# A change to a kernel

A Trainium2 kernel in raw Bass. Each change is traced through the code before it is run; then its result is given, and at the end why.

## The inputs

From the reference program:

~~~python
kernel_name = 'mk_macaron_d2_jaxref_r8_ed6a13'
~~~

The reference program's inputs, by name, type and shape:

~~~text
L0_attn_x: float32 [4, 256, 256]
L0_attn_Wq: float32 [2048, 256]
L0_attn_Wk: float32 [512, 256]
L0_attn_Wv: float32 [512, 256]
L0_attn_Wo: float32 [256, 2048]
L0_ffn_w_gate_up: float32 [2048, 256]
L0_ffn_w_down: float32 [256, 1024]
L1_attn_W_qkv: float32 [768, 256]
L1_attn_W_o: float32 [256, 256]
L1_ffn_gate_w: float32 [8, 256]
L1_ffn_w_gate: float32 [8, 256, 176]
L1_ffn_w_up: float32 [8, 256, 176]
L1_ffn_w_down: float32 [8, 176, 256]
L1_ffn_sw_gate: float32 [256, 704]
L1_ffn_sw_up: float32 [256, 704]
L1_ffn_sw_down: float32 [704, 256]
L1_ffn_shared_gate_w: float32 [256, 1]
~~~

## The kernel

This version passes the check below. Parts that the changes do not touch are left out, as marked.

~~~python
import math
from contextlib import ExitStack
import concourse.bass as bass
from concourse import mybir
P = 128
D = 256
KD = D // P
NB = 4
S = 256
TOK = NB * S
TT = TOK // P
HALF = TOK // 2
TPH = HALF // P
UPH = 2
INTER = 1024
JF = INTER // P
E, I_EXP, I_SH = 8, 176, 704
JM = -(-(E * I_EXP + I_SH) // P)
# ... lines 19 to 25 left out
H1, DH1 = 16, 16
SC1 = DH1 ** -0.5
VC1 = DH1 + 1
NG1 = H1
BLK1 = 3
EPS = 1e-5
SX = 2.0 ** 6
SW = 2.0 ** 10
SH = 2.0 ** 5
SQ = 2.0 ** 4
SP = 2.0 ** 10
SR = 2.0 ** 8
A_N, B_N, C_N, D_N = GLU + D, 4 * D, GLU, D
F32, F16, BF16 = mybir.dt.float32, mybir.dt.float16, mybir.dt.bfloat16
# ... lines 40 to 43 left out
def macaron(nc, x_in, wa_in, wb_in, wc_in, wd_in, wg_in, rope0_in, rope1_in, mask_in, idf_in,
            tri_in, sel_in, out):
    ds = bass.ds
    ctx = ExitStack()
    with ctx:
# ... lines 49 to 52 left out
        WA = sb("WA", [P, A_N * (JF + 1)], F32)
        WB = sb("WB", [P, B_N * (JF + 1)], F32)
# ... lines 55 to 59 left out
        WD16 = WB[:, 0:D_N * 8].bitcast(F16).rearrange("p (c s n) -> p c s n", c=8, s=2)
# ... lines 61 to 63 left out
        XT = sb("XT", [P, 2, KD, TOK], F16)
# ... lines 65 to 69 left out
        T1 = sb("T1", [P, 2, HALF], F32)
        T2 = sb("T2", [P, 2, HALF], F32)
        T3 = sb("T3", [P, HALF], F32)
        NK0 = 2 * KV0 * HALF
        KVR = sb("KVR", [P, NK0 + 2 * TT * KV0 * P], F16)
        KT0 = KVR[:, 0:NK0].rearrange("p (s g t) -> p s g t", s=2, g=KV0)
        V0 = KVR[:, NK0:].rearrange("p (s t n) -> p s t n", s=2, t=TT)
        KZ1 = KVR[:, 0:H1 * HALF].rearrange("p (h t) -> p h t", h=H1)
        QT1 = KVR[:, H1 * HALF:].rearrange("p (h t) -> p h t", t=HALF)
        ARENA = sb("ARENA", [P, 3584], F32)
# ... lines 80 to 84 left out
        QK1 = ARENA[:, 0:2048].bitcast(F16).rearrange("p (a h n) -> p a h n", a=2, h=2 * H1)
# ... lines 86 to 95 left out
        VB1 = WA[:, 0:TT * H1 * VC1].bitcast(F16).rearrange("p (s t h n) -> p s t h n", s=2, t=TT, h=H1)
        O1S = WA[:, 2304:2304 + TT * D].rearrange("p (t n) -> p t n", t=TT)
        ROPE0 = sb("ROPE0", [P, 2, S], F32)
        ROPE1 = sb("ROPE1", [P, 2, 2, DH1], F32)
# ... lines 100 to 108 left out
        PS = ctx.enter_context(nc.psum_tensor("PS", [P, 8, 512], F32))
# ... lines 110 to 123 left out
        turned, turned_hi, turned_lo = sem("turned"), sem("turned_hi"), sem("turned_lo")
# ... lines 125 to 136 left out
        kz_zero, ones_set = sem("kz_zero"), sem("ones_set")
        qk1_in, v1_in, v1_hi, v1_lo = sem("qk1_in"), sem("v1_in"), sem("v1_hi"), sem("v1_lo")
        rope1_mul, rope1_sum, qk1_hi, qk1_lo = (sem(n) for n in ("rope1_mul", "rope1_sum", "qk1_hi", "qk1_lo"))
        qk1_turned, q1_copied, k1_copied = sem("qk1_turned"), sem("q1_copied"), sem("k1_copied")
        scores1, max1_done, shift1_done, shifted1 = (sem(n) for n in ("scores1", "max1_done", "shift1_done", "shifted1"))
        exp1_done, pt1_done, pt1_hi, pt1_lo = (sem(n) for n in ("exp1_done", "pt1_done", "pt1_hi", "pt1_lo"))
        pv1_done, recip1_done, o1_done, proj1_done = (sem(n) for n in ("pv1_done", "recip1_done", "o1_done", "proj1_done"))
        block = ctx.enter_context(nc.Block())
        def after(eng, semaphore, count):
            if not isinstance(count, int) or count > 0:
                eng.wait_ge(semaphore, count)
# ... lines 148 to 154 left out
        ROUTED = [(3, 0), (3, 1), (6, 0), (6, 1)]
        def turn_count(n, u):
            return UPH * TURNS.index((n, u // UPH)) + u % UPH
# ... lines 158 to 161 left out
        def y_ready(eng, phase, u):
# ... lines 163 to 166 left out
            elif phase == 1:
                eng.wait_ge(proj_done, NS0 * hf + NS0 - 1 + u % UPH)
            else:
                eng.wait_ge(proj1_done, u + 1)
# ... lines 171 to 189 left out
        def wait_split(eng, count):
            eng.wait_ge(w_lo, count)
            eng.wait_ge(w_lo_pool, count)
        def splits(f, hf, j):
# ... lines 194 to 199 left out
            if (f, hf) == (1, 1):
                return [split_c(3 * JF + 2 * j, JF + j), split_d(j)]
            if (f, hf) == (2, 0) and isinstance(j, int) and j == 0:
                return [split_c(W_ALL - 1, JM - 1)]
# ... lines 204 to 210 stand in the diff
                side(f, hf, j)
            pairs = (TILES[f] - 1) // 2 - ((f, hf) == (0, 0))
            with eng.Fori((first - 1) // 2, pairs) as pair:
                for e in range(2):
                    step(f, hf, 2 * pair + 1 + e, 1 - e)
            for j in range(2 * pairs + 1, TILES[f]):
                step(f, hf, j, j % 2)
# ... lines 218 to 221 left out
        P0, P1 = H0 // 2, H1 // 4
        N_CONST = 3
        ROUTE_STEPS = 14
        def half_of(q, hf):
# ... lines 226 to 231 stand in the diff
            return 2 * hf + i if i < 2 else 4 + i
        @block.sync
        def _(sp):
            x3 = x_in.rearrange("b (t p) d -> p (b t) d", p=P)
            o3 = out.rearrange("b (t p) d -> p (b t) d", p=P)
            sp.dma_start(X[:, 0:TPH, :], x3[:, 0:TPH, :]).then_inc(dma_x[0], 16)
            sp.dma_start(WA[:, A_N:2 * A_N], wa_in[:, 0:A_N]).then_inc(dma_a[0], 16)
            sp.dma_start(WA[:, 2 * A_N:3 * A_N], wa_in[:, A_N:2 * A_N]).then_inc(dma_a[1], 16)
            sp.dma_start(X[:, TPH:, :], x3[:, TPH:, :]).then_inc(dma_x[1], 16)
# ... lines 241 to 253 left out
        def _(pool):
            pl = nc.gpsimd
            pl.memset(ZERO[:, :], 0.0).then_inc(zeroed, 1)
            pl.memset(NHALF[:, :], -0.5).then_inc(zeroed, 1)
            pl.memset(LNSP[:, :], math.log(SP)).then_inc(zeroed, 1)
            pl.memset(SEL[:, :], 0.0).then_inc(zeroed, 1)
            pl.memset(CMB[:, :, :], 0.0).then_inc(zeroed, 1)
            pl.memset(SWT[:, :], SW).then_inc(zeroed, 1)
            pool.wait_ge(zeroed, 6)
            pl.dma_start(SEL[0:32, :], sel_in).then_inc(dma_sel, 16)
            def turn(n, hf):
                for u in range(UPH * hf, UPH * hf + UPH):
                    c = norm_count(n, u)
                    pool.wait_ge(bn_done, 2 * c + 2)
                    pl.tensor_scalar(RSTD[:, u, 0, :], MV[:, u, :, 1], SX ** -2, EPS * SX ** -2,
                                     ALU.mult, ALU.add).then_inc(var_scaled, 1)
                    pool.wait_ge(var_scaled, c + 1)
                    pl.tensor_tensor(RSTD[:, u, 1, :], RSTD[:, u, 0, :], NHALF[:, :],
                                     ALU.pow).then_inc(rstd_done, 1)
# ... lines 273 to 278 left out
            def glu_step(f, hf, j, a):
                for x in splits(f, hf, j):
                    split(*x)
            def glu_side(f, hf, j):
                if j == 0:
                    turn(*HOSTED[f, hf])
            def rope_sine(r, a):
                pool.wait_ge(rope_swap, 2 * r + 2)
                t2 = T2[:, a, :].rearrange("p (b t) -> p b t", b=2)
                pl.tensor_tensor(t2, t2, ROPE0[:, 1:2, :].broadcast_to([P, 2, S]), ALU.mult).then_inc(rope_sin, 1)
            def rope_add(r, a):
                pool.wait_ge(rope_cos, r + 1)
                pool.wait_ge(rope_sin, r + 1)
                pl.tensor_tensor(T1[:, a, :], T1[:, a, :], T2[:, a, :], ALU.add).then_inc(rope_sum, 1)
            def step0(hf, p, x):
# ... lines 294 to 302 left out
                pl.tensor_tensor(pr, pr, rs.broadcast_to([P, 2, S]), ALU.mult).then_inc(norm_done, 1)
                if x % 2 and more:
                    rope_sine(r + 2 + x // 2, x // 2)
            def attention0(hf, n, th):
                for i in range(KV0 + 2):
                    rope_sine(RU * hf + i, i % 2)
                    rope_add(RU * hf + i, i % 2)
                    if i == (3 if hf else 2):
                        turn(n, th)
                for x in range(4):
                    step0(hf, 0, x)
                with pool.Fori(1, P0 - 1) as p:
                    for x in range(4):
# ... lines 316 to 338 stand in the diff
            run_glu(pool, 0, 0, glu_step, glu_side)
            run_glu(pool, 0, 1, glu_step, glu_side)
            pool.wait_ge(dma_const, 16 * N_CONST)
            attention0(0, 1, 1)
            attention0(1, 2, 0)
            run_glu(pool, 1, 0, glu_step, glu_side)
            run_glu(pool, 1, 1, glu_step, glu_side)
            run_glu(pool, 2, 0, glu_step, lambda f, hf, j: None)
            pool.wait_ge(proj_done, 2 * NS0)
            pool.wait_ge(w_lo_pool, W_ALL)
            k6 = KZ1.rearrange("p (h e) t -> p h e t", e=2)
            pl.memset(k6[P // 2:, :, 0, :], 0.0).then_inc(kz_zero, 1)
            pool.wait_ge(kz_zero, 1)
            pl.memset(k6[0:P // 2, :, 1, :], 0.0).then_inc(kz_zero, 1)
            pool.wait_ge(kz_zero, 2)
            pool.wait_ge(down_done, STEPS[2])
            pl.memset(VB1[:, 0, :, :, DH1:], 1.0).then_inc(ones_set, 1)
            pool.wait_ge(ones_set, 1)
            pl.memset(VB1[:, 1, :, :, DH1:], 0.0).then_inc(ones_set, 1)
# ... lines 358 to 365 stand in the diff
            sc = nc.scalar
            act.dma_start(IDF[:, :], idf_in).then_inc(dma_id, 16)
            act.dma_start(WGR[:, :, :], wg_in).then_inc(dma_wg, 16)
            act.dma_start(T3[:, 0:P], mask_in).then_inc(dma_mask, 16)
            for dst, src in ((ROPE0, rope0_in), (ROPE1, rope1_in), (TRI, tri_in)):
                act.dma_start(dst.ap(), src).then_inc(dma_const, 16)
            def split(c, raw, hi, lo, back):
                after(act, w_lo, c - back + 1)
                after(act, w_lo_pool, c - back + 1)
                sc.activation(hi, raw, ACT.Copy, scale=SW).then_inc(w_hi, 1)
            def turn_high(n, hf):
                for u in range(UPH * hf, UPH * hf + UPH):
                    act.wait_ge(turned, turn_count(n, u) + 1)
                    sc.activation(XT[:, 0, :, u * S:(u + 1) * S],
                                  PS[:, u, :].rearrange("p (k t) -> p k t", k=KD), ACT.Copy).then_inc(turned_hi, 1)
            def routing(n, hf):
                m = ROUTED.index((n, hf))
                act.wait_ge(route, ROUTE_STEPS * m + 2)
                sc.activation(RE[:, 1, :, 0:E], RE[:, 0, :, 0:E], ACT.Exp).then_inc(route_act, 1)
                sc.activation(RE[:, 1, :, E:GATES], RL[:, :, E:GATES], ACT.Tanh, scale=0.5).then_inc(route_act, 1)
            def glu_step(f, hf, j, a):
# ... lines 387 to 391 left out
                sc.activation(T1[:, 0, :], PS[:, GATE[a], :], ACT.Tanh, scale=0.5 / (SX * SW)).then_inc(tanh_done, 1)
# ... lines 393 to 399 left out
                sc.activation(HH[:, a, 0, :], T3[:, :], ACT.Copy).then_inc(hid_hi, 1)
            def glu_side(f, hf, j):
# ... lines 402 to 441 left out
            def attention0(hf, n, th):
                r = RU * hf
                def value_high(i):
                    t = TPH * hf + i
                    act.wait_ge(v_in, t + 1)
                    sc.activation(V0[:, 0, t, :], PS[:, value_bank(hf, i), :], ACT.Copy,
                                  scale=SQ / (SX * SW)).then_inc(v_hi, 1)
# ... lines 449 to 464 left out
                turn_high(n, th)
# ... lines 466 to 468 left out
                    step0(hf, 0, x)
                with act.Fori(1, P0 - 1) as p:
                    for x in range(4):
# ... lines 472 to 488 stand in the diff
                    after(act, pv1_done, g - 3)
                    for i in range(2):
                        act.wait_ge(pt1_done, 2 * g - 3 + i)
                        sc.activation(pt1_part(q % 2, 0, i), PS[:, 6 + i, 0:BLK1 * P], ACT.Copy).then_inc(pt1_hi, 1)
                if lagged(p, q, 0, P1):
                    act.wait_ge(shifted1, g + 1)
                    bank = 4 if q % 2 else 2 * hf
                    sc.activation(PR1[:, q % 2, :].rearrange("p (b n) -> p b n", b=2),
# ... lines 497 to 525 stand in the diff
                step1(hf, P1, 0)
                step1(hf, P1, 1)
                turn_high(5, hf)
            act.wait_ge(dma_a[0], 16)
            split(*split_a(0))
            turn_high(0, 0)
            act.wait_ge(dma_wg, 16)
            sc.activation(WGS[:, 0, :, :], WGR[:, :, :], ACT.Copy, scale=SW).then_inc(wg_hi, 1)
            act.wait_ge(dma_a[1], 16)
            split(*split_a(1))
            run_glu(act, 0, 0, glu_step, glu_side)
            act.wait_ge(dma_b[0], 16)
            run_glu(act, 0, 1, glu_step, glu_side)
# ... lines 539 to 542 left out
                step0(1, P0, x)
            act.wait_ge(dma_c[0], 16)
            run_glu(act, 1, 0, glu_step, glu_side)
            act.wait_ge(dma_c[1], 16)
# ... lines 547 to 553 stand in the diff
            run_glu(act, 3, 1, glu_step, glu_side)
        @block.vector
        def _(dve):
            v = nc.vector
            def split(c, raw, hi, lo, back):
                dve.wait_ge(w_hi, c + 1)
                v.scalar_tensor_tensor(share(lo, 0), share(raw, 0), SW, share(hi, 0), ALU.mult,
                                       ALU.subtract).then_inc(w_lo, 1)
            def add_phase(phase, u):
                y_ready(dve, phase, u)
                v.scalar_tensor_tensor(X[:, 2 * u:2 * u + 2, :], y_tiles(u), Y_SCALE[phase],
                                       X[:, 2 * u:2 * u + 2, :], ALU.mult, ALU.add).then_inc(x_sum, 1)
            def turn_stats(n, hf, units=range(UPH)):
                phase = n - 1 if n < 5 else 4
                for u in (UPH * hf + i for i in units):
                    c = norm_count(n, u)
                    if n:
                        add_phase(phase, u)
                        dve.wait_ge(x_sum, phase * NB + u + 1)
                    else:
                        dve.wait_ge(dma_x[hf], 16)
                    for t in range(2):
                        v.bn_stats(BST[:, u, t, :], X[:, 2 * u + t, :]).then_inc(bn_half, 1)
                    dve.wait_ge(bn_half, 2 * c + 2)
                    for t in range(2):
                        v.bn_aggr(MV[:, u, t, :], BST[:, u, t, :]).then_inc(bn_done, 1)
            def turn_norm(n, hf):
                for u in range(UPH * hf, UPH * hf + UPH):
                    dve.wait_ge(rstd_done, norm_count(n, u) + 1)
                    for t in range(2):
                        v.tensor_scalar(XN[:, u % 2, t, :], X[:, 2 * u + t, :], MV[:, u, t, 0:1],
                                        RSTD[:, u, 1, t:t + 1], ALU.subtract, ALU.mult).then_inc(xn_done, 1)
            def turn_low(n, hf):
                for u in range(UPH * hf, UPH * hf + UPH):
                    dve.wait_ge(turned_hi, turn_count(n, u) + 1)
                    v.tensor_tensor(XT[:, 1, :, u * S:(u + 1) * S], PS[:, u, :].rearrange("p (k t) -> p k t", k=KD),
                                    XT[:, 0, :, u * S:(u + 1) * S], ALU.subtract).then_inc(turned_lo, 1)
# ... lines 591 to 627 left out
            def routing_turned(n, hf):
                dve.wait_ge(cmb_turned, ROUTED.index((n, hf)) + 1)
                v.tensor_copy(CBT[:, hf, :], PS[:, 2 * hf + 1, 0:HALF // 2].bitcast(F16)).then_inc(cbt_done, 1)
            def glu_step(f, hf, j, a):
# ... lines 632 to 634 left out
                v.scalar_tensor_tensor(T2[:, 0, :], T1[:, 0, :], 1.0, PS[:, GATE[a], :], ALU.add,
                                       ALU.mult).then_inc(gated, 1)
# ... lines 637 to 639 left out
                scale = 0.5 * SH / (SX * SW) ** 2 / (1 if f < 2 else SR)
                v.scalar_tensor_tensor(T3[:, :], T2[:, 0, :], scale, PS[:, UP, :], ALU.mult,
                                       ALU.mult).then_inc(up_mul, 1)
                if f >= 2:
                    dve.wait_ge(comb_done, st - STEPS[2] + 1)
                    dve.wait_ge(up_mul, st + 1)
                    v.tensor_tensor(T3[:, :], T3[:, :], PS[:, COMB, :], ALU.mult).then_inc(comb_mul, 1)
# ... lines 647 to 649 left out
                v.tensor_tensor(HH[:, a, 1, :], T3[:, :], HH[:, a, 0, :], ALU.subtract).then_inc(hid_lo, 1)
            def glu_side(f, hf, j):
# ... lines 652 to 654 left out
                        add_phase(5, 0)
                        add_phase(5, 1)
                    return
                if j < 3:
# ... lines 659 to 666 stand in the diff
                dve.wait_ge(rope_swap, 2 * r + 2)
                after(dve, rope_lo, r - 1)
                v.tensor_tensor(T1[:, a, :].rearrange("p (b t) -> p b t", b=2),
                                PS[:, bank, :].rearrange("p (b t) -> p b t", b=2),
                                ROPE0[:, 0:1, :].broadcast_to([P, 2, S]), ALU.mult).then_inc(rope_cos, 1)
            def rope_low(r, a, lo, hi):
                dve.wait_ge(rope_hi, r + 1)
                v.tensor_tensor(lo, T1[:, a, :], hi, ALU.subtract).then_inc(rope_lo, 1)
            def step0(hf, p, x):
                st, r = NS0 * hf + 4 * p + x, RU * hf + KV0 + 2 * p
                more, before = not (isinstance(p, int) and p >= P0 - 1), not (isinstance(p, int) and p in (0, P0))
                if lagged(p, x, 0, P0):
# ... lines 679 to 683 left out
                    v.tensor_scalar(ST[:, x % 2, 1, :], ST[:, x % 2, 0, :], -SC0 / SQ ** 2, None,
                                    ALU.mult).then_inc(shift_done, 1)
# ... lines 686 to 693 left out
                if lagged(p, x, 2, P0):
                    dve.wait_ge(pt_hi, st - 1)
                    bank = odd_bank(hf) + 1 if x % 2 else 6
                    v.scalar_tensor_tensor(PT0[:, x % 2, 1, :], PS[:, bank, :], SP, PT0[:, x % 2, 0, :], ALU.mult,
                                           ALU.subtract).then_inc(pt_lo, 1)
# ... lines 699 to 701 left out
                if lagged(p, x, 3, P0):
                    dve.wait_ge(ot_hi, st - 2)
                    v.scalar_tensor_tensor(OT0[:, 1 - x % 2, 1, :], PS[:, OB, 0:S], 1 / SP, OT0[:, 1 - x % 2, 0, :],
                                           ALU.mult, ALU.subtract).then_inc(ot_lo, 1)
            def attention0(hf, n, th):
                r = RU * hf
                def value_low(i):
                    t = TPH * hf + i
                    dve.wait_ge(v_hi, t + 1)
                    v.scalar_tensor_tensor(V0[:, 1, t, :], PS[:, value_bank(hf, i), :], SQ / (SX * SW),
                                           V0[:, 0, t, :], ALU.mult, ALU.subtract).then_inc(v_lo, 1)
# ... lines 713 to 730 left out
                turn_low(n, th)
                for i in range(2):
                    rope_low(r + KV0 + i, i, QT0[:, i, 1, :], QT0[:, i, 0, :])
                for x in range(4):
                    step0(hf, 0, x)
                with dve.Fori(1, P0 - 1) as p:
                    for x in range(4):
# ... lines 738 to 751 stand in the diff
                if lagged(p, q, 0, P1):
                    dve.wait_ge(scores1, g + 1)
                    bank = 4 if a else 2 * hf
                    for qt, cols in ((0, slice(0, P)), (1, slice(P, 3 * P))):
                        v.tensor_reduce(ST[:, a, qt, :], PS[:, bank:bank + 2, cols], AX.X,
                                        ALU.max).then_inc(max1_done, 1)
                if lagged(p, q, 0, P1):
                    dve.wait_ge(max1_done, 2 * g + 2)
                    v.tensor_scalar(MB1[:, a, :], ST[:, a, 0:2, :].rearrange("p q b -> p (q b)"), -1.0, None,
                                    ALU.mult).then_inc(shift1_done, 1)
                if item := lagged(p, q, 3, P1):
# ... lines 763 to 765 left out
                    dve.wait_ge(pv1_done, g - 2)
                    v.reciprocal(r1, o[:, :, DH1:VC1]).then_inc(recip1_done, 1)
                if lagged(p, q, 2, P1):
                    for i in range(2):
                        dve.wait_ge(pt1_hi, 2 * g - 3 + i)
                        v.tensor_tensor(pt1_part(a, 1, i), PS[:, 6 + i, 0:BLK1 * P], pt1_part(a, 0, i),
                                        ALU.subtract).then_inc(pt1_lo, 1)
                if item:
                    dve.wait_ge(recip1_done, g - 2)
# ... lines 775 to 813 stand in the diff
                for q in range(3):
                    step1(hf, P1, q)
                turn_low(5, hf)
            dve.wait_ge(dma_id, 16)
            v.tensor_copy(IDH[:, :], IDF[:, :]).then_inc(narrowed, 1)
            v.tensor_copy(IDB[:, :], IDF[:, :]).then_inc(narrowed, 1)
            turn_stats(0, 0)
            split(*split_a(0))
            turn_norm(0, 0)
            dve.wait_ge(dma_mask, 16)
            v.tensor_copy(MASK[:, :], T3[:, 0:P]).then_inc(narrowed, 1)
            turn_low(0, 0)
            dve.wait_ge(narrowed, 3)
            dve.wait_ge(wg_hi, 1)
            v.scalar_tensor_tensor(WGS[:, 1, :, :], WGR[:, :, :], SW, WGS[:, 0, :, :], ALU.mult,
                                   ALU.subtract).then_inc(wg_lo, 1)
            split(*split_a(1))
            glu(0, 0)
            glu(0, 1)
            dve.wait_ge(dma_const, 16 * N_CONST)
            attention0(0, 1, 1)
            attention0(1, 2, 0)
            for x in range(3):
                step0(1, P0, x)
# ... lines 838 to 844 stand in the diff
            glu(3, 1)
            for u in range(UPH, NB):
                add_phase(5, u)
        @block.tensor
        def _(pe):
            te = nc.tensor
            def product(dst, left, right, first=True, last=True):
                for n, (a, b) in enumerate(PASSES):
                    ins = te.matmul(dst, left(a), right(b), start=first and n == 0, stop=last and n == 2,
                                    skip_group_check=True)
                return ins
            def turn(n, hf):
                for u in range(UPH * hf, UPH * hf + UPH):
                    if n == 5:
                        pe.wait_ge(o1_done, NG1 * (hf + 1))
                    else:
                        pe.wait_ge(xn_done, 2 * norm_count(n, u) + 2)
                    for t in range(2):
                        for k in range(KD):
                            src = O1S[:, 2 * u + t, k * P:(k + 1) * P] if n == 5 else XN[:, u % 2, t, k * P:(k + 1) * P]
                            ins = te.transpose(PS[:, u, k * S + t * P:k * S + (t + 1) * P], src, IDF[:, :])
                    ins.then_inc(turned, 1)
# ... lines 867 to 869 left out
            def route_logits(n, hf):
                pe.wait_ge(turned_lo, turn_count(n, UPH * hf + 1) + 1)
                if (n, hf) == (3, 0):
                    pe.wait_ge(wg_lo, 1)
                for t in range(TPH):
                    tok = slice((TPH * hf + t) * P, (TPH * hf + t + 1) * P)
# ... lines 876 to 892 left out
            def last_down(f, hf):
                j = TILES[f] - 1
                down(f, hf, j, j % 2, steps_before(f, hf) + j)
            def glu(f, hf, tail):
                w, n = weights(f), GLU_TURN[f]
                tok = slice(hf * HALF, (hf + 1) * HALF)
                def step(f, hf, j, a):
                    st = steps_before(f, hf) + j
                    start = isinstance(j, int) and j == 0
                    if start:
                        pe.wait_ge(turned_lo, turn_count(n, UPH * hf + 1) + 1)
                    if (f, hf) == (0, 0):
                        wait_split(pe, j + 1)
                    if (f, hf) == (2, 0) and isinstance(j, int) and j in (0, 4):
                        wait_split(pe, W_ALL if j else W_ALL - 1)
                    after(pe, gated, st if start else st - 1)
                    for k in range(KD):
                        ins = product(PS[:, GATE[a], :], lambda s: w[:, j, s, k * P:(k + 1) * P],
                                      lambda s: XT[:, s, k, tok], k == 0, k == KD - 1)
                    ins.then_inc(gate_done, 1)
                    if start:
                        tail[0]()
                    after(pe, up_mul, st)
                    for k in range(KD):
                        ins = product(PS[:, UP, :], lambda s: w[:, j, s, D + k * P:D + (k + 1) * P],
                                      lambda s: XT[:, s, k, tok], k == 0, k == KD - 1)
                    ins.then_inc(up_done, 1)
                    if f >= 2:
                        if start:
                            pe.wait_ge(cbt_done, ROUTED.index((n, hf)) + 1)
                        after(pe, comb_mul, st - STEPS[2])
                        te.matmul(PS[:, COMB, :], SEL[:, ds(j * P, P)], CBT[:, hf, :], start=True,
                                  stop=True).then_inc(comb_done, 1)
                    if start:
                        tail[1]()
                        clear(hf)
                    else:
                        down(f, hf, j - 1, 1 - a, st - 1)
                def side(f, hf, j):
                    t = HOSTED[f, hf]
                    if t and j == 2:
# ... lines 934 to 940 stand in the diff
                pe.wait_ge(rope_cos, read)
                for k in range(KD):
                    ins = product(PS[:, bank, :], lambda s: WB16[:, h, s, k * P:(k + 1) * P],
                                  lambda s: XT[:, s, k, hf * HALF:(hf + 1) * HALF], k == 0, k == KD - 1)
# ... lines 945 to 989 left out
            def attention0(hf, n, th):
                r = RU * hf
                tok = slice(hf * HALF, (hf + 1) * HALF)
# ... lines 993 to 999 left out
                pe.wait_ge(turned_lo, turn_count(1, UPH * hf + 1) + 1)
# ... lines 1001 to 1018 left out
                turn(n, th)
                pe.wait_ge(v_lo, TPH * (hf + 1))
                clear(hf)
                pe.wait_ge(turned_lo, turn_count(n, UPH * th + 1) + 1)
                for x in range(4):
                    step0(hf, 0, x)
                with pe.Fori(1, P0 - 1) as p:
                    for x in range(4):
# ... lines 1027 to 1042 stand in the diff
                for i in range(2):
                    for qt, c0 in ((0, 0), (1, P)):
                        te.matmul(PS[:, bank + i, c0:c0 + (qt + 1) * P],
                                  QT1[:, 2 * p + q // 2, i * S + qt * P:i * S + (qt + 1) * P],
                                  KZ1[:, 4 * p + q, i * S:i * S + (qt + 1) * P], start=qt == 0, stop=False,
# ... lines 1048 to 1051 left out
            def step1(hf, p, q):
                g = NG1 * hf + 4 * p + q
# ... lines 1054 to 1063 left out
                if item := lagged(p, q, 3, P1):
# ... lines 1065 to 1074 left out
                    ins.then_inc(pv1_done, 1)
# ... lines 1076 to 1079 left out
                if lagged(p, q, 0, P1):
                    pe.wait_ge(shift1_done, g + 1)
                    for i in range(2):
                        for qt, c0 in ((0, 0), (1, P)):
                            n = (qt + 1) * P
                            ins = te.matmul(PS[:, bank + i, c0:c0 + n], IDB[:, :],
                                            MB1[:, a, 2 * qt + i:2 * qt + i + 1].broadcast_to([P, n]),
# ... lines 1087 to 1124 stand in the diff
                        step1(hf, p, q)
                for q in range(4):
                    step1(hf, P1 - 1, q)
                for q in range(3):
                    step1(hf, P1, q)
                turn(5, hf)
                for u in range(UPH * hf, UPH * hf + UPH):
                    pe.wait_ge(turned_lo, turn_count(5, u) + 1)
                    for t in range(2):
                        for k in range(KD):
                            ins = product(y_tiles(u)[:, t, :], lambda s: XT[:, s, k, (2 * u + t) * P:(2 * u + t + 1) * P],
                                          lambda s: WD16[:, 6 + k, s, :], k == 0, k == KD - 1)
# ... lines 1137 to 1162 left out
def _pack(np, t):
    def feats(w):
        return np.stack([w[:P], w[P:]], axis=1)
    def glu(gate, up, down):
        n = -(-gate.shape[1] // P) * P
        g, u, d = np.zeros((D, n), np.float32), np.zeros((D, n), np.float32), np.zeros((n, D), np.float32)
        g[:, :gate.shape[1]], u[:, :gate.shape[1]], d[:gate.shape[1]] = gate, up, down
        return [np.concatenate([feats(g[:, c:c + P]).reshape(P, D), feats(u[:, c:c + P]).reshape(P, D),
                                d[c:c + P]], axis=1) for c in range(0, n, P)]
# ... lines 1172 to 1179 left out
    side = lambda n, s: np.concatenate([t["L1_ffn_w_" + n].transpose(1, 0, 2).reshape(D, E * I_EXP), t["L1_ffn_sw_" + s]], axis=1)
# ... lines 1181 to 1187 left out
def _tables(np):
    f = np.float32
    scale = f(SQ / (SX * SW))
# ... lines 1191 to 1224 left out
~~~

## The check

Each version is built for the chip and then run in the instruction-level simulator with its race detector on. The run must end, and the outputs must be finite and agree with the reference within bounds. A version can fail by a data race, a semaphore race, a deadlock, NaN or inf, wrong values, a read of memory that it has not written, or a refusal by the build. The simulator fills memory that was never written with NaN and refuses most reads of bytes that still belong to an earlier tile.

## Change 1, to the kernel above

~~~diff
--- before.py
+++ after.py
@@ -204,7 +204,20 @@
             return []
         HOSTED = {(0, 0): (0, 1), (0, 1): (1, 0), (1, 0): (2, 1), (1, 1): (3, 0), (2, 0): (3, 1),
                   (2, 1): (4, 0), (3, 0): (6, 1), (3, 1): None}
-        def run_glu(eng, f, hf, step, side):
+        def run_glu(eng, f, hf, step, side, tile=None):
+            if (f, hf) == (2, 1):
+                for j in range(3):
+                    step(f, hf, j, j % 2)
+                    side(f, hf, j)
+                with eng.Fori(0, TPH // 2) as b:
+                    for e in range(2):
+                        for x in range(3):
+                            tile(2 * b + e, e, x)
+                            step(f, hf, 3 + 6 * b + 3 * e + x, (1 + e + x) % 2)
+                        tile(2 * b + e, e, 3)
+                for j in range(3 + 3 * TPH, JM):
+                    step(f, hf, j, j % 2)
+                return
             first = 5 if HOSTED[f, hf] in ROUTED else 3
             for j in range(first):
                 step(f, hf, j, j % 2)
@@ -226,6 +239,14 @@
             return slice(hf * HALF, (hf + 1) * HALF)
         def odd_bank(hf):
             return 2 * (1 - hf)
+        def qk_bank(hf, i):
+            return 2 + i % 2 if hf else 0
+        def v_bank(hf, i):
+            return 4 + i % 2 if hf else 1
+        def turned_bank(hf):
+            return 6 if hf else 0
+        def place(hf, i):
+            return i % 2 if hf else 1
         def pt1_part(a, s, i):
             return PT1[:, a, s, i * BLK1 * P:(i + 1) * BLK1 * P]
         def value_bank(hf, i):
@@ -316,23 +337,17 @@
                         step0(hf, p, x)
                 for x in range(4):
                     step0(hf, P0 - 1, x)
-            def attention1(hf, n, th):
-                for i in range(TPH):
-                    t, a = TPH * hf + i, i % 2
-                    pool.wait_ge(rope1_mul, 3 * t + 3)
-                    after(pool, qk1_hi, 2 * t)
-                    after(pool, qk1_lo, 2 * t)
-                    pl.tensor_tensor(T3[:, :], T1[:, a, :], T2[:, a, :], ALU.add).then_inc(rope1_sum, 1)
-                    t4 = T3[:, :].rearrange("p (h o n) -> p h o n", o=1, n=DH1)
-                    pool.wait_ge(qk1_hi, 2 * t + 2)
-                    q4 = QK1[:, a, 0:H1, :].rearrange("p h (c s n) -> p h c s n", c=2, s=2)
-                    k4 = QK1[:, a, H1:, :].rearrange("p h (s c n) -> p h s c n", c=2, s=2)
-                    pl.tensor_tensor(q4[:, :, :, 1, :], t4[:, 0:H1].broadcast_to([P, H1, 2, DH1]),
-                                     q4[:, :, :, 0, :], ALU.subtract).then_inc(qk1_lo, 1)
-                    pl.tensor_tensor(k4[:, :, 1, :, :], t4[:, H1:].broadcast_to([P, H1, 2, DH1]),
-                                     k4[:, :, 0, :, :], ALU.subtract).then_inc(qk1_lo, 1)
-                    if i == 1:
-                        turn(n, th)
+            def tile1(hf, t, a):
+                pool.wait_ge(rope1_mul, 3 * t + 3)
+                pl.tensor_tensor(T1[:, a, :], T1[:, a, :], T2[:, a, :], ALU.add).then_inc(rope1_sum, 1)
+                t4 = T1[:, a, :].rearrange("p (h o n) -> p h o n", o=1, n=DH1)
+                pool.wait_ge(qk1_hi, 2 * t + 2)
+                q4 = QK1[:, a, 0:H1, :].rearrange("p h (c s n) -> p h c s n", c=2, s=2)
+                k4 = QK1[:, a, H1:, :].rearrange("p h (s c n) -> p h s c n", c=2, s=2)
+                pl.tensor_tensor(q4[:, :, :, 1, :], t4[:, 0:H1].broadcast_to([P, H1, 2, DH1]),
+                                 q4[:, :, :, 0, :], ALU.subtract).then_inc(qk1_lo, 1)
+                pl.tensor_tensor(k4[:, :, 1, :, :], t4[:, H1:].broadcast_to([P, H1, 2, DH1]),
+                                 k4[:, :, 0, :, :], ALU.subtract).then_inc(qk1_lo, 1)
             turn(0, 0)
             split(*split_a(0))
             split(*split_a(1))
@@ -358,8 +373,13 @@
             pool.wait_ge(ones_set, 2)
             turn(3, 1)
             turn(4, 0)
-            attention1(0, 4, 1)
-            attention1(1, 6, 0)
+            with pool.Fori(0, TPH) as t:
+                tile1(0, t, place(0, 0))
+            turn(4, 1)
+            for i in range(TPH):
+                tile1(1, TPH + i, place(1, i))
+                if i == 1:
+                    turn(6, 0)
             turn(6, 1)
         @block.scalar
         def _(act):
@@ -472,17 +492,34 @@
                         step0(hf, p, x)
                 for x in range(4):
                     step0(hf, P0 - 1, x)
-            def copies1(hf, i):
-                t = TPH * hf + i
+            def values1_high(hf, i, t):
+                act.wait_ge(v1_in, t + 1)
+                sc.activation(VB1[:, 0, t, :, 0:DH1], PS[:, v_bank(hf, i), 0:D].rearrange("p (h n) -> p h n", n=DH1),
+                              ACT.Copy, scale=SQ / (SX * SW)).then_inc(v1_hi, 1)
+            def qk1_high(hf, t, a):
+                act.wait_ge(rope1_sum, t + 1)
+                t4 = T1[:, a, :].rearrange("p (h o n) -> p h o n", o=1, n=DH1)
+                q4 = QK1[:, a, 0:H1, :].rearrange("p h (c s n) -> p h c s n", c=2, s=2)
+                k4 = QK1[:, a, H1:, :].rearrange("p h (s c n) -> p h s c n", c=2, s=2)
+                sc.activation(q4[:, :, :, 0, :], t4[:, 0:H1].broadcast_to([P, H1, 2, DH1]),
+                              ACT.Copy).then_inc(qk1_hi, 1)
+                sc.activation(k4[:, :, 0, :, :], t4[:, H1:].broadcast_to([P, H1, 2, DH1]),
+                              ACT.Copy).then_inc(qk1_hi, 1)
+            def copies1(hf, i, t):
                 act.wait_ge(qk1_turned, t + 1)
-                q = PS[:, 6, :].bitcast(F16).rearrange("p (h t) -> p h t", t=P)
-                k = PS[P // 2:, 7, :].bitcast(F16).rearrange("p (h t) -> p h t", t=P)
-                after(act, pv1_done, NG1 * hf)
-                sc.activation(QT1[:, :, i * P:(i + 1) * P], q, ACT.Copy).then_inc(q1_copied, 1)
-                act.wait_ge(kz_zero, 2)
+                q = PS[:, turned_bank(hf), :].bitcast(F16).rearrange("p (h t) -> p h t", t=P)
+                k = PS[P // 2:, turned_bank(hf) + 1, :].bitcast(F16).rearrange("p (h t) -> p h t", t=P)
+                sc.activation(QT1[:, :, ds(i * P, P)], q, ACT.Copy).then_inc(q1_copied, 1)
                 act.wait_ge(k1_copied, t + 1)
-                sc.activation(KZ1.rearrange("p (h e) t -> p h e t", e=2)[P // 2:, :, 1, i * P:(i + 1) * P], k,
+                sc.activation(KZ1.rearrange("p (h e) t -> p h e t", e=2)[P // 2:, :, 1, ds(i * P, P)], k,
                               ACT.Copy).then_inc(q1_copied, 1)
+            def tile1(t, e, x):
+                if x == 0:
+                    values1_high(0, e, t)
+                if x == 1:
+                    qk1_high(0, t, place(0, e))
+                if x == 2:
+                    copies1(0, t, t)
             def step1(hf, p, q):
                 g = NG1 * hf + 4 * p + q
                 if lagged(p, q, 2, P1):
@@ -497,29 +534,24 @@
                                   PS[:, bank:bank + 2, 0:384], ACT.Exp, bias=LNSP[:, :],
                                   scale=SC1 / SQ ** 2).then_inc(exp1_done, 1)
             def attention1(hf, n, th):
-                for i in range(TPH):
-                    t, a = TPH * hf + i, i % 2
-                    act.wait_ge(v1_in, t + 1)
-                    sc.activation(VB1[:, 0, t, :, 0:DH1], PS[:, 4 + a, 0:D].rearrange("p (h n) -> p h n", n=DH1),
-                                  ACT.Copy, scale=SQ / (SX * SW)).then_inc(v1_hi, 1)
-                    act.wait_ge(rope1_sum, t + 1)
-                    if i >= 2:
-                        act.wait_ge(qk1_turned, t - 1)
-                    t4 = T3[:, :].rearrange("p (h o n) -> p h o n", o=1, n=DH1)
-                    q4 = QK1[:, a, 0:H1, :].rearrange("p h (c s n) -> p h c s n", c=2, s=2)
-                    k4 = QK1[:, a, H1:, :].rearrange("p h (s c n) -> p h s c n", c=2, s=2)
-                    sc.activation(q4[:, :, :, 0, :], t4[:, 0:H1].broadcast_to([P, H1, 2, DH1]),
-                                  ACT.Copy).then_inc(qk1_hi, 1)
-                    sc.activation(k4[:, :, 0, :, :], t4[:, H1:].broadcast_to([P, H1, 2, DH1]),
-                                  ACT.Copy).then_inc(qk1_hi, 1)
-                    if i:
-                        copies1(hf, i - 1)
-                copies1(hf, TPH - 1)
-                turn_high(n, th)
-                if (n, th) in ROUTED:
+                if hf:
+                    for i in range(TPH):
+                        t = TPH + i
+                        values1_high(hf, i, t)
+                        if i >= 2:
+                            act.wait_ge(qk1_turned, t - 1)
+                        qk1_high(hf, t, place(hf, i))
+                        if i == 1:
+                            act.wait_ge(pv1_done, NG1)
+                        if i:
+                            copies1(hf, i - 1, t - 1)
+                    copies1(hf, TPH - 1, TT - 1)
+                    turn_high(n, th)
                     routing(n, th)
                 for q in range(4):
                     step1(hf, 0, q)
+                    if q == 2 and hf == 0:
+                        turn_high(n, th)
                 with act.Fori(1, P1) as p:
                     for q in range(4):
                         step1(hf, p, q)
@@ -547,7 +579,8 @@
             act.wait_ge(dma_d, 16)
             run_glu(act, 1, 1, glu_step, glu_side)
             run_glu(act, 2, 0, glu_step, glu_side)
-            run_glu(act, 2, 1, glu_step, glu_side)
+            act.wait_ge(kz_zero, 2)
+            run_glu(act, 2, 1, glu_step, glu_side, tile1)
             attention1(0, 4, 1)
             attention1(1, 6, 0)
             run_glu(act, 3, 0, glu_step, glu_side)
@@ -659,8 +692,8 @@
                     (turn_stats, turn_norm, turn_low)[j](*t)
                 if t in ROUTED and j >= 3:
                     (routing_ranks, routing_weights)[j - 3](*t)
-            def glu(f, hf):
-                run_glu(dve, f, hf, glu_step, glu_side)
+            def glu(f, hf, tile=None):
+                run_glu(dve, f, hf, glu_step, glu_side, tile)
                 if HOSTED[f, hf] in ROUTED:
                     routing_turned(*HOSTED[f, hf])
             def rope_cosine(r, bank, a):
@@ -738,14 +771,34 @@
                         step0(hf, p, x)
                 for x in range(4):
                     step0(hf, P0 - 1, x)
-            def copies1(hf, i):
-                t = TPH * hf + i
+            def rotate1(hf, i, t):
+                a = place(hf, i)
+                dve.wait_ge(qk1_in, t + 1)
+                ps = PS[:, qk_bank(hf, i), :]
+                p2, t2 = (x.rearrange("p (h n e) -> p h n e", n=DH1 // 2, e=2) for x in (ps, T2[:, a, :]))
+                sn = ROPE1[:, i % 2:i % 2 + 1, 1, :].rearrange("p o (n e) -> p o n e", e=2)
+                v.tensor_tensor(T1[:, a, :].rearrange("p (h n) -> p h n", n=DH1), ps.rearrange("p (h n) -> p h n", n=DH1),
+                                ROPE1[:, i % 2:i % 2 + 1, 0, :].broadcast_to([P, 2 * H1, DH1]),
+                                ALU.mult).then_inc(rope1_mul, 1)
+                for e in range(2):
+                    v.tensor_tensor(t2[:, :, :, e], p2[:, :, :, 1 - e],
+                                    sn[:, :, :, e].broadcast_to([P, 2 * H1, DH1 // 2]),
+                                    ALU.mult).then_inc(rope1_mul, 1)
+                dve.wait_ge(v1_hi, t + 1)
+                v.scalar_tensor_tensor(VB1[:, 1, t, :, 0:DH1],
+                                       PS[:, v_bank(hf, i), 0:D].rearrange("p (h n) -> p h n", n=DH1),
+                                       SQ / (SX * SW), VB1[:, 0, t, :, 0:DH1], ALU.mult,
+                                       ALU.subtract).then_inc(v1_lo, 1)
+            def copies1(hf, i, t):
                 dve.wait_ge(qk1_turned, t + 1)
-                dve.wait_ge(kz_zero, 2)
-                after(dve, pv1_done, NG1 * hf)
-                k = PS[0:P // 2, 7, :].bitcast(F16).rearrange("p (h t) -> p h t", t=P)
-                v.tensor_copy(KZ1.rearrange("p (h e) t -> p h e t", e=2)[0:P // 2, :, 0, i * P:(i + 1) * P],
+                k = PS[0:P // 2, turned_bank(hf) + 1, :].bitcast(F16).rearrange("p (h t) -> p h t", t=P)
+                v.tensor_copy(KZ1.rearrange("p (h e) t -> p h e t", e=2)[0:P // 2, :, 0, ds(i * P, P)],
                               k).then_inc(k1_copied, 1)
+            def tile1(t, e, x):
+                if x == 0:
+                    rotate1(0, e, t)
+                if x == 2:
+                    copies1(0, t, t)
             def step1(hf, p, q):
                 g = NG1 * hf + 4 * p + q
                 a = q % 2
@@ -775,39 +828,28 @@
                     v.tensor_tensor(O1S[:, TPH * hf:TPH * hf + 4, ds((4 * item[0] + item[1]) * DH1, DH1)],
                                     o[:, :, 0:DH1], r1.broadcast_to([P, 4, DH1]), ALU.mult).then_inc(o1_done, 1)
             def attention1(hf, n, th):
-                for i in range(TPH):
-                    t, a = TPH * hf + i, i % 2
-                    dve.wait_ge(qk1_in, t + 1)
-                    after(dve, rope1_sum, t - 1)
-                    ps = PS[:, 2 * hf + a, :]
-                    p2, t2 = (x.rearrange("p (h n e) -> p h n e", n=DH1 // 2, e=2) for x in (ps, T2[:, a, :]))
-                    sn = ROPE1[:, a:a + 1, 1, :].rearrange("p o (n e) -> p o n e", e=2)
-                    v.tensor_tensor(T1[:, a, :].rearrange("p (h n) -> p h n", n=DH1),
-                                    ps.rearrange("p (h n) -> p h n", n=DH1),
-                                    ROPE1[:, a:a + 1, 0, :].broadcast_to([P, 2 * H1, DH1]),
-                                    ALU.mult).then_inc(rope1_mul, 1)
-                    for e in range(2):
-                        v.tensor_tensor(t2[:, :, :, e], p2[:, :, :, 1 - e],
-                                        sn[:, :, :, e].broadcast_to([P, 2 * H1, DH1 // 2]),
-                                        ALU.mult).then_inc(rope1_mul, 1)
-                    dve.wait_ge(v1_hi, t + 1)
-                    v.scalar_tensor_tensor(VB1[:, 1, t, :, 0:DH1], PS[:, 4 + a, 0:D].rearrange("p (h n) -> p h n", n=DH1),
-                                           SQ / (SX * SW), VB1[:, 0, t, :, 0:DH1], ALU.mult,
-                                           ALU.subtract).then_inc(v1_lo, 1)
-                    if i:
-                        copies1(hf, i - 1)
-                    if i == 0:
-                        turn_stats(n, th)
-                    if i == 2:
-                        turn_norm(n, th)
-                copies1(hf, TPH - 1)
-                turn_low(n, th)
-                if (n, th) in ROUTED:
+                if hf:
+                    for i in range(TPH):
+                        t = TPH + i
+                        dve.wait_ge(qk1_lo, 2 * t - 2)
+                        rotate1(hf, i, t)
+                        if i == 1:
+                            dve.wait_ge(pv1_done, NG1)
+                        if i:
+                            copies1(hf, i - 1, t - 1)
+                        if i == 0:
+                            turn_stats(n, th)
+                        if i == 2:
+                            turn_norm(n, th)
+                    copies1(hf, TPH - 1, TT - 1)
+                    turn_low(n, th)
                     routing_ranks(n, th)
                     routing_weights(n, th)
                     routing_turned(n, th)
                 for q in range(4):
                     step1(hf, 0, q)
+                    if hf == 0 and q < 3:
+                        (turn_stats, turn_norm, turn_low)[q](n, th)
                 with dve.Fori(1, P1) as p:
                     for q in range(4):
                         step1(hf, p, q)
@@ -838,7 +880,8 @@
             glu(1, 0)
             glu(1, 1)
             glu(2, 0)
-            glu(2, 1)
+            dve.wait_ge(kz_zero, 2)
+            glu(2, 1, tile1)
             attention1(0, 4, 1)
             attention1(1, 6, 0)
             glu(3, 0)
@@ -934,7 +977,7 @@
                         turn(*t)
                     if t in ROUTED and j == 3:
                         route_logits(*t)
-                run_glu(pe, f, hf, step, side)
+                run_glu(pe, f, hf, step, side, tile1)
                 if HOSTED[f, hf] in ROUTED:
                     route_turn(*HOSTED[f, hf])
             def queries(hf, h, bank, r, read):
@@ -1027,16 +1070,34 @@
                         step0(hf, p, x)
                 for x in range(4):
                     step0(hf, P0 - 1, x)
-            def turn_qk(hf, i):
-                t, a = TPH * hf + i, i % 2
+            def project1(hf, i, t):
+                for k in range(KD):
+                    ins = product(PS[:, qk_bank(hf, i), :].rearrange("p (c n) -> p c n", c=2),
+                                  lambda s: XT[:, s, k, ds(t * P, P)], lambda s: WD16[:, 3 * k:3 * k + 2, s, :],
+                                  k == 0, k == KD - 1)
+                ins.then_inc(qk1_in, 1)
+                if hf and i >= 2:
+                    pe.wait_ge(v1_lo, t - 1)
+                for k in range(KD):
+                    ins = product(PS[:, v_bank(hf, i), 0:D], lambda s: XT[:, s, k, ds(t * P, P)],
+                                  lambda s: WD16[:, 3 * k + 2, s, :], k == 0, k == KD - 1)
+                ins.then_inc(v1_in, 1)
+            def turn_qk(hf, t, a):
                 pe.wait_ge(qk1_lo, 2 * t + 2)
-                after(pe, q1_copied, 2 * t)
                 for x in range(H1):
                     src = QK1[:, a, :, :].rearrange("p h n -> p (h n)")[:, x * P:(x + 1) * P]
-                    dst = PS[:, 6 if x < H1 // 2 else 7, :].bitcast(F16)
+                    dst = PS[:, turned_bank(hf) + x // (H1 // 2), :].bitcast(F16)
                     y = x % (H1 // 2)
                     ins = te.transpose(dst[:, y * P:(y + 1) * P], src, IDH[:, :])
                 ins.then_inc(qk1_turned, 1)
+            def tile1(t, e, x):
+                if x == 0:
+                    project1(0, e, t)
+                if x == 2:
+                    pe.wait_ge(v1_lo, t + 1)
+                    turn_qk(0, t, place(0, e))
+                if x == 3:
+                    pe.wait_ge(q1_copied, 2 * t + 2)
             def scores_of(hf, p, q):
                 bank = 4 if q % 2 else 2 * hf
                 after(pe, exp1_done, NG1 * hf + 4 * p + q - 1)
@@ -1087,38 +1148,31 @@
                                             start=False, stop=qt == 1, skip_group_check=True)
                     ins.then_inc(shifted1, 1)
             def attention1(hf, n, th):
-                pe.wait_ge(turned_lo, turn_count(4, UPH * hf + 1) + 1)
-                for i in range(TPH):
-                    t, a = TPH * hf + i, i % 2
-                    tok = slice(t * P, (t + 1) * P)
-                    if i >= 2:
-                        pe.wait_ge(rope1_mul, 3 * t - 3)
-                    for k in range(KD):
-                        ins = product(PS[:, 2 * hf + a, :].rearrange("p (c n) -> p c n", c=2),
-                                      lambda s: XT[:, s, k, tok], lambda s: WD16[:, 3 * k:3 * k + 2, s, :],
-                                      k == 0, k == KD - 1)
-                    ins.then_inc(qk1_in, 1)
-                    if (hf, i) == (0, 0):
-                        last_down(2, 1)
-                    if i >= 2:
-                        pe.wait_ge(v1_lo, t - 1)
-                    for k in range(KD):
-                        ins = product(PS[:, 4 + a, 0:D], lambda s: XT[:, s, k, tok],
-                                      lambda s: WD16[:, 3 * k + 2, s, :], k == 0, k == KD - 1)
-                    ins.then_inc(v1_in, 1)
-                    if i:
-                        turn_qk(hf, i - 1)
-                turn_qk(hf, TPH - 1)
-                turn(n, th)
-                pe.wait_ge(turned_lo, turn_count(n, UPH * th + 1) + 1)
-                if (n, th) in ROUTED:
+                if hf:
+                    pe.wait_ge(turned_lo, turn_count(4, UPH + 1) + 1)
+                    for i in range(TPH):
+                        t = TPH + i
+                        if i >= 2:
+                            pe.wait_ge(rope1_mul, 3 * t - 3)
+                        project1(hf, i, t)
+                        if i:
+                            after(pe, q1_copied, 2 * t - 2)
+                            turn_qk(hf, t - 1, place(hf, i - 1))
+                    pe.wait_ge(q1_copied, 2 * TT - 2)
+                    turn_qk(hf, TT - 1, place(hf, TPH - 1))
+                    turn(n, th)
                     route_logits(n, th)
                     route_turn(n, th)
                     pe.wait_ge(cbt_done, ROUTED.index((n, th)) + 1)
+                else:
+                    last_down(2, 1)
                 pe.wait_ge(ones_set, 2)
                 pe.wait_ge(q1_copied, 2 * TPH * (hf + 1))
                 scores_of(hf, 0, 0)
                 for q in range(4):
+                    if q == 3 and hf == 0:
+                        turn(n, th)
+                        pe.wait_ge(turned_lo, turn_count(n, UPH * th + 1) + 1)
                     step1(hf, 0, q)
                 with pe.Fori(1, P1 - 1) as p:
                     for q in range(4):
~~~

### Trace

1. The diff in order.
 - `run_glu`: gains `tile`, with a special path for (2,1).
 - New helpers `qk_bank`, `v_bank`, `turned_bank`, `place`: half 0 gives banks 0, 1, 0-1 and slot 1.
 - Pool: `attention1` becomes `tile1`, working on T1, T2, QK1, `rope1_sum` and `qk1_lo`. Its tail becomes a loop plus `turn(4, 1)`.
 - ACT: `values1_high`, `qk1_high`, `copies1`, `tile1`; half 0 leaves `attention1`; `kz_zero` is waited before (2,1).
 - DVE: `rotate1`, `copies1`, `tile1`, the same move, and the same `kz_zero` wait.
 - PE: `run_glu(..., tile1)`, `project1`, `turn_qk`, `tile1`; `attention1` loses its half 0 loop and the `turned_lo` wait that headed it.

2. Loop counts. JM = ceil((8*176 + 704)/128) = ceil(16.5) = 17. Steps 0, 1, 2 run first. The loop has TPH // 2 = 2 trips of six steps. Trip 0 gives j = 3, 4, 5 with a = 1, 0, 1, then j = 6, 7, 8 with a = 0, 1, 0. Trip 1 gives j = 9 to 14. The tail is j = 15, 16, since 3 + 3*4 = 15. Every a equals j % 2. `last_down(2, 1)` does step 16 in `attention1(0)`. The counts agree on all engines.

3. `kz_zero` and the Pool order. Pool issues its memsets after `run_glu(pool, 2, 0, ...)`, waiting `proj_done` and `w_lo_pool`, both produced before f = 2 ends. ACT and DVE wait `kz_zero` 2 before (2,1). `turn(3, 1)` follows the `ones_set` memsets, which need `down_done` at STEPS[2]. No cycle appears: (2,0) needs Pool's `turn(3, 1)` only from j = 1 on, and that needs only work up to j = 0.

4. Slot 1 of T1 and T2. The GLU step uses `T1[:, 0, :]` and `T2[:, 0, :]`, while `place(0, e)` is 1, so no overlap shows. Can `rotate1` of t + 1 overwrite T1[1] while Pool or ACT still reads it? DVE's `copies1` for t waits `qk1_turned` t + 1, which PE raises after `qk1_lo` 2t + 2, and Pool raises that after `qk1_hi` 2t + 2. All readers of T1[1] and QK1[1] are behind DVE by then. For t = 0 the values are 1, 2, 2; for t = 3 they are 4, 8, 8. Closed. How QK1's part of ARENA lies against HH or XN is in lines left out, so nothing rests on it.

5. Banks 0 and 1 inside one tile. `project1` writes bank 0 (q, k) and bank 1 (v). `rotate1` on DVE reads bank 0, waits `v1_hi`, then reads bank 1 and raises `v1_lo`. PE waits `v1_lo` t + 1 and `qk1_lo` 2t + 2 before `turn_qk` transposes into banks 0 and 1. `rope1_mul` 3t + 3 was met by Pool before `qk1_lo`, so the bank 0 reads are done. Closed.

6. Banks 0 and 1 from tile t to t + 1. At x = 3 PE waits `q1_copied` 2t + 2. ACT's second increment for tile t follows its wait on `k1_copied` t + 1, so the DVE copy is done too. For t = 0 the count is 2, for t = 2 it is 6, for t = 3 it is 8. Closed by `pe.wait_ge(q1_copied, 2 * t + 2)`.

7. What precedes tile 0 on PE? HOSTED[(2,1)] is (4,0). At j = 2 PE's `side` runs `turn(4, 0)`: after `xn_done`, it transposes into `PS[:, u, ...]` for u = 0 and 1, that is banks 0 and 1, and each unit ends with `ins.then_inc(turned, 1)`. ACT's `turn_high` waits `turned`, reads `PS[:, u, :]` and writes `XT[:, 0, ...]`. DVE's `turn_low` waits `turned_hi`, reads the same bank and writes `XT[:, 1, ...]`, raising `turned_lo`. DVE's copy sits in its own side at j = 2.

8. Next on PE after `side(2, 1, 2)` is `tile(0, 0, 0)`, which is `project1(0, 0, 0)`. Its first instructions are matmuls into `PS[:, qk_bank(0, 0), :]`, bank 0, reading `XT[:, s, k, ds(0, P)]`, tokens of unit 0. Is there a wait between? `project1` has only `if hf and i >= 2: pe.wait_ge(v1_lo, t - 1)`, skipped with hf = 0. `tile1` at x = 0 has none, and `run_glu` adds none.

9. Could an earlier wait cover `turned_lo` of (4,0)? Step 2's waits are `gated`, `up_mul`, `comb_mul` and those of `down` for step 1. All precede `turn(4, 0)` in PE order, and `turned_lo` for it cannot rise until that turn is done. So no earlier wait can cover it. The only place left is `turn` itself, whose printed body ends at `then_inc(turned, 1)`. Lines 867 to 869 follow it unseen, but `attention0` calls `turn(n, th)` and later waits `turned_lo` explicitly, as did the removed `pe.wait_ge(turned_lo, turn_count(4, UPH * hf + 1) + 1)`. That shows the wait belonging to the caller. The new text keeps this wait only under `if hf:`, with `turn_count(4, UPH + 1)`.

10. Consequence. PE may start `project1(0, 0, 0)` as soon as the transposes are issued. Its write to bank 0 meets ACT's `turn_high` read and DVE's `turn_low` read of bank 0 unordered. Its XT reads meet their writes unordered too, and tile 0's v product does the same with bank 1 for unit 1. The Trainium skill's PSUM page says a TensorE write and a ScalarE or VectorE access to one bank and quadrant at once raise a collision rather than stall; ordering has to come from semaphores. The XT read would otherwise take the previous contents, but the unordered access comes first.

11. Remaining places. In `attention1(0)`, `turn(4, 1)` on PE at q == 3 is followed by its `turned_lo` wait. DVE issues stats, norm and low at q = 0, 1, 2, and ACT issues high at q == 2. Half 1 keeps its waits: `q1_copied`, `pv1_done` NG1, `rope1_mul`. The `ds(...)` slices with register t are plain dynamic offsets; no refusal shows in the printed lines.

12. Weighing: counts, slot reuse and tile-to-tile bank reuse are closed. The open place is PE's first projection against the turn of (4,0): the removed wait has no replacement for half 0. No semaphore orders these accesses on any schedule, so a race detector should report a data race on bank 0 or XT before any value is compared.

Verdict before the run: it fails with a data race (chance of passing: 6 in 100).

### Result

The version produced NaN or inf.

~~~text
NonfiniteError: XT has 10605 nonfinite elements, 16.18194580078125%
~~~

## Trying a fix

Steps 8 to 10 found it. 10605 at 16.18% means 65536 elements, fitting one `turn_high` or `turn_low` slice of XT (128 x 2 x 256): float16 can overflow on a projection scaled by SX*SW. Half 0 needs its `turned_lo` wait ahead of `project1`.

~~~diff
--- before.py
+++ after.py
@@ -1093,4 +1093,5 @@
             def tile1(t, e, x):
                 if x == 0:
+                    pe.wait_ge(turned_lo, turn_count(4, UPH - 1) + 1)
                     project1(0, e, t)
                 if x == 2:
~~~

The wait holds the first projection until both units of turn (4, 0) have been read from banks 0 and 1 and written to XT; later tiles find the count already met. DVE reaches `turn_low` before its first `tile1`, needing only matmuls already issued, so no cycle shows. The remaining risk is an overlap in the unprinted ARENA layout, or a race that the nonfinite values hid; the printed orderings make both less likely. Chance of passing: 85 in 100.

The patched version passed the check.

The pass confirms that the missing `turned_lo` wait was the fault, and no second one showed in the check; the patched version was not run on a chip. The run does not show which of `turn_high` and `turn_low` met the overflow. The patch cures the fault and keeps the change whole. `turn_low` also waits for ACT's `turn_high`, not only for matmuls already issued; ACT's call of it lies in lines left out, so the expectation of no cycle rested on them too. The wait is repeated for all four tiles, where from the second on it is already met; one wait ahead of the loop would also do.

## Why change 1 failed

The rule: an engine may overwrite PSUM that other engines read, or read a buffer that they fill, only after semaphores order it behind those reads and writes. `turn_low` raises `turned_lo` after both reads of the bank and both XT writes, so one wait covers them. Before the change, `pe.wait_ge(turned_lo, turn_count(4, UPH * hf + 1) + 1)` headed `attention1` for both halves. The same accesses would be unordered on a chip, and the Trainium skill's PSUM page says that the hardware does not arbitrate such collisions.

The trace in hindsight. Steps 7 to 10 found the missing wait. The error is in step 10's "the unordered access comes first" and step 12's "before any value is compared". Both assume that the race detector must speak before the data does, and neither follows the corrupted value forward.

The printed code allowed that. `turn_high` copies bank u into `XT = sb("XT", [P, 2, KD, TOK], F16)` with `ACT.Copy` and no scale, while `values1_high` reads a product of the same kind with `scale=SQ / (SX * SW)`. With `SX = 2.0 ** 6` and `SW = 2.0 ** 10`, an unscaled product of magnitude about 1 passes 65504, the largest finite F16 value. For wrong values step 10 considered only stale XT contents on PE's side, not the overwritten bank on the side of ACT and DVE. That these lag PE here is likely, since PE goes on from `turn` without waiting for them, but no timing is printed.

To carry over. When a block moves into another loop, carry over the waits at its head that no other ordering replaces, here the one guarding PSUM banks that a transpose shares. When an order is missing, also follow the wrong value into its destination dtype, since an overflow on a narrow write may be reported first.
